# A change to a kernel

A Trainium2 kernel in raw Bass. Each change is traced through the code before it is run; then its result is given, and at the end why.

## The reference

~~~python
import numpy as np
import jax
import jax.numpy as jnp
def _softmax(x, axis=-1):
    return jax.nn.softmax(x, axis=axis)
def _gelu(x):
    return jax.nn.gelu(x, approximate=True)
def _silu(x):
    return jax.nn.silu(x)
def _sigmoid(x):
    return jax.nn.sigmoid(x)
def _layernorm(x, axis=-1, eps=1e-5):
    m = jnp.mean(x, axis=axis, keepdims=True)
    v = jnp.var(x, axis=axis, keepdims=True)
    return (x - m) / jnp.sqrt(v + eps)
def _scatter_add(tgt, idx, src, axis=0):
    return tgt.at[idx].add(src)
def _segment_sum(src, seg, n):
    return jax.ops.segment_sum(src, seg, n)
kernel_name = 'mk_adj_preln_d1_adj_256_0c8b20'
def setup_inputs(seed: int = 0):
    np.random.seed(seed)
    _w = jnp.asarray
    def _rec_inputs():
        import jax
        import jax.numpy as jnp
        _gk = jax.random.key(seed)
        x = -0.0002928 + 1 * jax.random.normal(jax.random.fold_in(_gk, 1), (8192, 256), jnp.float32)
        _a = jax.random.bernoulli(jax.random.fold_in(_gk, 2), 0.00195312, (8192, 8192))
        adj = _a.astype(jnp.int32)
        return x, adj
    x, adj = _rec_inputs()
    def _L0_gnn_setup():
        import jax, jax.numpy as jnp
        import numpy as np
        N = 16384
        F_IN = 256
        F_OUT = 256
        key = jax.random.key(seed)
        k1, k2, k3 = jax.random.split(key, 3)
        x = jax.random.normal(k1, (N, F_IN), dtype=jnp.float32)
        adj = jax.random.randint(k2, (N, N), 0, 2, dtype=jnp.int32)
        stdv = np.sqrt(6.0 / (2 * F_IN + F_OUT)).astype(np.float32)
        weight = jax.random.uniform(k3, (2 * F_IN, F_OUT), dtype=jnp.float32, minval=-stdv, maxval=stdv)
        bias = jnp.zeros((F_OUT,), dtype=jnp.float32)
        return {'x': x, 'adj': adj, 'weight': weight, 'bias': bias}
    _L0_gnn_all = _L0_gnn_setup()
    _L0_gnn_in = {k: v for k, v in _L0_gnn_all.items() if k in ('weight', 'bias', )}
    del _L0_gnn_all
    return {
        "x": x,
        "adj": adj,
        "L0_gnn_weight": _L0_gnn_in["weight"],
        "L0_gnn_bias": _L0_gnn_in["bias"],
    }
def reference(x, adj, L0_gnn_weight, L0_gnn_bias):
    import jax
    import jax.numpy as jnp
    def _L0_gnn_ref(x, adj, weight, bias):
        import jax, jax.numpy as jnp
        import numpy as np
        N = 16384
        F_IN = 256
        F_OUT = 256
        a = adj.astype(x.dtype)
        deg = jnp.sum(a, axis=1, keepdims=True)
        x1 = a @ x / deg
        n_x = jnp.concatenate([x1, x], axis=1)
        return n_x @ weight + bias
    h = jnp.maximum(_layernorm(x, axis=-1), 0.0)
    x = x + _L0_gnn_ref(h, adj, L0_gnn_weight, L0_gnn_bias)
    return x
_drawn_inputs = setup_inputs
def setup_inputs(seed=0):
    import zlib
    import numpy as np
    out = dict(_drawn_inputs(seed))
    spreads = {'L0_gnn_bias': (0.0, 0.1)}
    factors = {}
    for name, (base, spread) in spreads.items():
        noise = np.random.default_rng([zlib.crc32(name.encode()), seed]).standard_normal(out[name].shape)
        drawn = base * np.exp(spread * noise) if base else spread * noise
        out[name] = jnp.asarray(drawn.astype(out[name].dtype))
    for name, factor in factors.items():
        out[name] = (out[name] * factor).astype(out[name].dtype)
    return out
~~~

## The kernel

This version passes the check below. Lines that stand in the diff are not repeated here, as marked.

~~~python
import concourse.bass as bass
from concourse import mybir
from contextlib import ExitStack
def graph_layer_kernel(nc: bass.Bass, x: bass.AP, adj: bass.AP, weight: bass.AP, bias: bass.AP, out: bass.AP):
    fp32, fp16, bf16 = mybir.dt.float32, mybir.dt.float16, mybir.dt.bfloat16
    i32, u32 = mybir.dt.int32, mybir.dt.uint32
    ALU = mybir.AluOpType
    ACT = mybir.ActivationFunctionType
    P = 128
    N, F = x.shape
    FO = weight.shape[1]
    Q = 4
    K = P // Q
    NT = N // P
    PAIRS = NT // 2
    C = N // Q
# ... lines 17 to 32 stand in the diff
            return ctx.enter_context(nc.sbuf_tensor(name, shape, dt))
        def ps(name, shape, dt):
# ... lines 35 to 57 stand in the diff
        wrec = sb("wrec", [P, 1], fp32)
        wscale = sb("wscale", [P, 1], fp32)
        unscale = sb("unscale", [P, 1], fp32)
        ident = sb("ident", [P, P], fp16)
        fold = sb("fold", [P, P], bf16)
        gmask = sb("gmask", [P, 3, Q], fp32)
        rowsum = sb("rowsum", [P, 2, Q], fp32)
        rest = sb("rest", [P, 2, Q], fp32)
        sumparts = sb("sumparts", [P, 2, 3, Q], bf16)
        zero = sb("zero", [P, Q], fp32)
        degq = sb("degq", [P, 3 * Q], fp32)
        deg = sb("deg", [P, 1], fp32)
        rdeg = sb("rdeg", [P, 2], fp32)
        stats = sb("stats", [P, 2, XB, 6], fp32)
        mv = sb("mv", [P, NB, XB, 2], fp32)
        var = sb("var", [P, NB, XB], fp32)
        mneg = sb("mneg", [P, NB, XB], fp32)
        std = sb("std", [P, NB, XB], fp32)
        r0 = sb("r0", [P, NB, XB], fp32)
# ... lines 77 to 90 stand in the diff
        stats_v = sem("stats_v")
        std_ready = sem("std_ready")
        recip_ready = sem("recip_ready")
# ... lines 94 to 104 stand in the diff
        deg_done = sem("deg_done")
        deg_read = sem("deg_read")
        deg_sum = sem("deg_sum")
        rdeg_ready = sem("rdeg_ready")
# ... lines 109 to 125 stand in the diff
                eng.wait_ge(s, v)
        def load_adj(eng, t, e, h, quadrants):
            for q in quadrants:
                eng.dma_start(stage[K * q:K * q + K, e, h, :, :],
                              adj_v[t, e, q, :, 2 * h:2 * h + 2, :]).then_inc(staged[e][h], 16)
        block = ctx.enter_context(nc.Block())
# ... lines 132 to 142 stand in the diff
                    load_adj(sp, t, e, h, quadrants)
            def load_xt(t):
                after(sp, fin_done, t * 2)
# ... lines 146 to 172 stand in the diff
                for g in range(Q):
                    sp.dma_start(out_v[PAIRS - 1, g, :, e, :], res[K * g:K * g + K, e, :]).then_inc(last_sent, 16)
            sp.wait_ge(last_sent, 2 * 16 * Q)
        @block.gpsimd
        def _(pool):
            made = [0]
            def step(ins):
                made[0] += 1
                ins.then_inc(cstep, 1)
                pool.wait_ge(cstep, made[0])
            step(pool.memset(ident[:, :], 0.0))
            step(pool.memset(fold[:, :], 0.0))
            step(pool.memset(gmask[:, :, :], 0.0))
            step(pool.memset(zero[:, :], 0.0))
            for m, d in [(ident, 0)] + [(fold, d) for d in range(1 - Q, Q)]:
                step(pool.affine_select(out=m[:, :], in_=m[:, :], compare_op=ALU.not_equal, fill=1.0,
                                        base=-K * d, pattern=[[-1, P]], channel_multiplier=1))
            for g in range(Q):
                last = pool.memset(gmask[K * g:K * g + K, :, g], 1.0)
            last.then_inc(consts, 1)
            def norm_scale(b):
                pool.wait_ge(recip_ready, b + 1)
                step(pool.tensor_tensor(r1[:, b], r0[:, b], r0[:, b], ALU.mult))
                step(pool.tensor_tensor(r1[:, b], r1[:, b], var[:, b], ALU.mult))
# ... lines 197 to 207 stand in the diff
                n = t * 8 + 4 * e
                rows, left, parts = rowsum[:, e], rest[:, e], sumparts[:, e]
                pool.tensor_tensor(parts[:, 0], rows, zero[:, :], ALU.add).then_inc(split_step, 1)
                pool.wait_ge(split_step, n + 1)
                pool.tensor_tensor(left, rows, parts[:, 0], ALU.subtract).then_inc(split_step, 1)
                pool.wait_ge(split_step, n + 2)
                pool.tensor_tensor(parts[:, 1], left, zero[:, :], ALU.add).then_inc(split_step, 1)
                pool.wait_ge(split_step, n + 3)
# ... lines 216 to 238 stand in the diff
            def send(t):
# ... lines 240 to 253 stand in the diff
        def _(act):
# ... lines 255 to 267 stand in the diff
                after(act, group_done, t * 8 + (4 * e + g - 1))
                if g == 0:
                    after(act, sums_split, t * 2 + (e - 1))
                nc.scalar.activation(cast[:, g % 2], stage[:, e, g // 2, g % 2], ACT.Copy,
                                     accum_out=rowsum[:, e, g:g + 1]).then_inc(cast_done, 1)
# ... lines 273 to 285 stand in the diff
            def tile(t, e, loading=True):
                cast_group(t, e, 0)
                cast_group(t, e, 1)
                scale_low(t - 1, e)
                if loading:
# ... lines 291 to 309 stand in the diff
                tile(t, 0)
                tile(t, 1)
            tile(PAIRS - 1, 0, loading=False)
# ... lines 313 to 319 stand in the diff
            def step(ins):
# ... lines 321 to 342 stand in the diff
                    after(dve, agg_done, t * 2 + (e - 1))
                nc.vector.transpose(adjT[:, e, :, g, :], cast32[:, g % 2].rearrange("p (t k) -> p t k", k=K))\
                  .then_inc(group_done, 1)
            def degree(t, e):
                dve.wait_ge(deg_done, t * 2 + (e + 1))
                nc.vector.tensor_tensor(degq[:, :], p_deg[:, 0:3 * Q], gmask[:, :, :].rearrange("p a g -> p (a g)"),
                                        ALU.mult).then_inc(deg_read, 1)
                dve.wait_ge(deg_read, t * 2 + (e + 1))
# ... lines 351 to 430 stand in the diff
            def degree(t, e):
                pe.wait_ge(sums_split, t * 2 + (e + 1))
# ... lines 433 to 507 stand in the diff
    import numpy as _np
    import concourse.bacc as _bacc
    from concourse import mybir as _mybir
    from concourse.bass_utils import run_bass_kernel_spmd as _run
    nc = _bacc.Bacc("TRN2", target_bir_lowering=False, num_devices=1)
    arrays, args = {}, []
    for name in _INS:
        a = _np.ascontiguousarray(inputs[name])
        arrays[f"in_{name}_dram"] = a
        args.append(nc.dram_tensor(f"in_{name}_dram", a.shape, _mybir.dt.from_np(a.dtype), kind="ExternalInput").ap())
    for i, (shape, dtype) in enumerate(_OUTS):
        dt = _mybir.dt.from_np(_np.dtype(dtype))
        args.append(nc.dram_tensor(f"out_{i}_dram", shape, dt, kind="ExternalOutput").ap())
    graph_layer_kernel(nc, *args)
    r = _run(nc, [arrays], core_ids=[0])
    return r.results[0]["out_0_dram"]
~~~

## The check

Each version is built for the chip and then run in the instruction-level simulator with its race detector on. The run must end, and the outputs must be finite and agree with the reference within bounds. A version can fail by a data race, a semaphore race, a deadlock, NaN or inf, wrong values, a read of memory that it has not written, or a refusal by the build. The simulator fills memory that was never written with NaN and refuses most reads of bytes that still belong to an earlier tile.

## Change 1, to the kernel above

~~~diff
--- before.py
+++ after.py
@@ -17,16 +17,20 @@
     FC = F // P
     SCALE = 2.0 ** 11
     EPS = 1e-5
-    XB = 8
+    XB = 4
     NB = NT // XB
-    NX = 3
-    ORDER = [('x', 3), ('adj', 0), ('x', 4), ('adj', 1), ('x', 5), ('x', 6), ('adj', 2), ('x', 7), ('adj', 3)]
-    WITH = [[], [0, 1], [], [2, 3], [], [4, 5], [6, 7], []]
-    assert Q == 4 and F == 256 and FO == 256 and F * SCALE ** 2 < 65504 ** 2 and len(WITH) == NB
+    STATS, NORM, RELU, HIGH, LOW, TRANS, EVAC, AGG = 7, 5, 4, 3, 2, 1, -1, -8
+    STEPS = range(-STATS, PAIRS - EVAC)
+    CAST_AT = {0: 0, 2: 1, 4: 2, 6: 3, 22: 4, 24: 5, 29: 6, 31: 7}
+    DEG_AT = 10
+    ORDER = [('x', b) for b in range(1, 6)] + [('adj', 0), ('x', 6), ('x', 7), ('adj', 1)] + \
+            [('x', b) for b in range(8, NB)]
+    assert Q == 4 and F == 256 and FO == 256 and F * SCALE ** 2 < 65504 ** 2 and NB == 16
     adj_v = adj.rearrange("(g t k e) (q c) -> t e q k g c", g=Q, k=K, e=2, q=Q)
-    xt_v = x.rearrange("(g t k e) f -> t g k e f", g=Q, k=K, e=2)
+    xt_v = out.rearrange("(g t k e) f -> t g k e f", g=Q, k=K, e=2)
     out_v = out.rearrange("(g t k e) f -> t g k e f", g=Q, k=K, e=2)
     xb_v = x.rearrange("(g b t k e) f -> b g k t (e f)", g=Q, b=NB, k=K, e=2)
+    z_v = out.rearrange("(g b t k e) f -> b g k t (e f)", g=Q, b=NB, k=K, e=2)
     ctx = ExitStack()
     with ctx:
         def sb(name, shape, dt):
@@ -35,23 +39,24 @@
             return ctx.enter_context(nc.psum_tensor(name, shape, dt))
         def sem(name):
             return ctx.enter_context(nc.semaphore(name))
-        hparts = sb("hparts", [P, NT, 2 * F], fp16)
+        gparts = sb("gparts", [P, NT, 2 * F], fp16)
         stage = sb("stage", [P, 2, 2, 2, C], i32)
         cast = sb("cast", [P, 2, C], fp16)
         adjT = sb("adjT", [P, 2, PAIRS, Q, K], u32)
-        work = sb("work", [P, NX * XB * F], fp32)
-        xwork = work[:, :].rearrange("p (n t f) -> p n t f", n=NX, t=XB)
-        xadj = adjT[:, 1].rearrange("p t g k -> p (t g k)").bitcast(fp32).rearrange("p (n t f) -> p n t f", n=2, t=XB)
-        xb = [xwork[:, b] for b in range(NX)] + [xadj[:, 0], xadj[:, 1]] + [xwork[:, b] for b in range(NX)]
+        xlast = sb("xlast", [P, 4 * XB * F], fp32)
+        work = sb("work", [P, 8 * F], fp32)
+        regions = [adjT[:, 1].rearrange("p t g k -> p (t g k)").bitcast(fp32)] + \
+                  [stage[:, 1, h].rearrange("p g c -> p (g c)").bitcast(fp32) for h in range(2)] + [xlast[:, :]]
+        xb = [r.rearrange("p (n t f) -> p n t f", n=4, t=XB)[:, i] for r in regions for i in range(4)]
+        wsb = xlast[:, 3 * XB * F:].rearrange("p (c s f) -> p c s f", c=FC, s=2)
+        hf = work[:, :].rearrange("p (n t f) -> p n t f", n=4, t=2)
         xt = work[:, 0:2 * F].rearrange("p (n f) -> p n f", n=2)
         res = work[:, 2 * F:4 * F].rearrange("p (n f) -> p n f", n=2)
-        aggp = work[:, 4 * F:6 * F].bitcast(fp16).rearrange("p (n a f) -> p n a f", n=2, a=2)
-        tsb = work[:, 6 * F:10 * F].bitcast(fp16).rearrange("p (n c a m) -> p n c a m", n=2, c=2 * FC, a=2)
-        low = work[:, 10 * F:11 * F]
-        aggf = work[:, 11 * F:12 * F]
-        wsb = sb("wsb", [P, 2 * FC, FO], fp32)
+        low = work[:, 4 * F:5 * F]
+        aggf = work[:, 5 * F:6 * F]
+        hT = sb("hT", [P, 2, 2, FC, 2, P], fp16)
+        wparts = sb("wparts", [P, 2, FC, 2 * FO], fp16)
         biasb = sb("biasb", [P, 2, FO], fp32)
-        wparts = sb("wparts", [P, 2 * FC, 2, FO], fp16)
         wmax = sb("wmax", [P, 1], fp32)
         wtop = sb("wtop", [P, 1], fp32)
         wpow = sb("wpow", [P, 1], fp32)
@@ -77,14 +82,16 @@
         r1 = sb("r1", [P, NB, XB], fp32)
         rs = sb("rs", [P, NB, XB], fp32)
         nb = sb("nb", [P, NB, XB], fp32)
-        p_agg = [ps(f"p_agg{i}", [P, 2 * F], fp32) for i in range(2)]
-        p_t = [ps(f"p_t{i}", [P, 2 * FC, 2, P], fp16) for i in range(2)]
-        p_out = [ps(f"p_out{i}", [P, 512], fp32) for i in range(2)]
+        p_agg0 = ps("p_agg0", [P, 2 * F], fp32)
         p_deg = ps("p_deg", [P, 512], fp32)
+        p_t = [ps(f"p_t{i}", [P, 2, FC, 2, P], fp16) for i in range(2)]
+        p_gz = [ps(f"p_gz{i}", [P, 2, 2 * FO], fp32) for i in range(2)]
+        p_agg = [p_agg0, p_gz[0][:, 0]]
         adj16 = adjT[:, :, :, :, :].bitcast(fp16).rearrange("p s t g (k e) -> p s t (g k) e", e=2)
         cast32 = cast[:, :, :].bitcast(u32)
         x_in = [sem(f"x_in{b}") for b in range(NB)]
         w_in = sem("w_in")
+        bias_in = sem("bias_in")
         staged = [[sem(f"staged{e}{h}") for h in range(2)] for e in range(2)]
         consts = sem("consts")
         cstep = sem("cstep")
@@ -94,11 +101,20 @@
         wmax_ready = sem("wmax_ready")
         wtop_ready = sem("wtop_ready")
         wscale_ready = sem("wscale_ready")
+        w_scaled = sem("w_scaled")
+        w_high = sem("w_high")
         w_ready = sem("w_ready")
         norm_ready = sem("norm_ready")
         relu_done = sem("relu_done")
         high_done = sem("high_done")
         h_ready = sem("h_ready")
+        hT_done = sem("hT_done")
+        hT_ready = sem("hT_ready")
+        gz_done = sem("gz_done")
+        g_high = sem("g_high")
+        z_done = sem("z_done")
+        g_ready = sem("g_ready")
+        z_sent = [sem(f"z_sent{r}") for r in range(4)]
         cast_done = sem("cast_done")
         group_done = sem("group_done")
         sums_split = sem("sums_split")
@@ -109,17 +125,13 @@
         agg_done = sem("agg_done")
         low_ready = sem("low_ready")
         agg_sum = sem("agg_sum")
-        agg_high = sem("agg_high")
-        agg_ready = sem("agg_ready")
-        t_done = sem("t_done")
-        t_ready = sem("t_ready")
-        out_done = sem("out_done")
         fin_done = sem("fin_done")
         xt_in = sem("xt_in")
         xt_ready = sem("xt_ready")
         sent = sem("sent")
         last_sent = sem("last_sent")
         split_step = sem("split_step")
+        wstep = sem("wstep")
         vstep = sem("vstep")
         def after(eng, s, v):
             if not isinstance(v, int) or v > 0:
@@ -132,11 +144,16 @@
         @block.sync
         def _(sp):
             def load_x(b):
-                if b >= NX + 2:
-                    sp.wait_ge(h_ready, b - NX - 1)
+                if b == NB - 1:
+                    sp.wait_ge(w_ready, 1)
                 for g in (0, 2, 1, 3):
                     sp.dma_start(xb[b][K * g:K * g + K].rearrange("p (t e) f -> p t (e f)", e=2),
                                  xb_v[b, g]).then_inc(x_in[b], 16)
+            def store_z(b):
+                sp.wait_ge(z_done, 2 * b + 2)
+                for g in (0, 2, 1, 3):
+                    sp.dma_start(z_v[b, g], xb[b][K * g:K * g + K].rearrange("p (t e) f -> p t (e f)", e=2))\
+                      .then_inc(z_sent[b // 4], 16)
             def load_tile(t, e, quadrants=(0, 1)):
                 for h in range(2):
                     sp.wait_ge(cast_done, t * 8 + (4 * e + 2 * h + 2 - 8))
@@ -146,27 +163,31 @@
                 for g in range(Q):
                     sp.dma_start(xt[K * g:K * g + K], xt_v[t, g]).then_inc(xt_in, 16)
             load_x(0)
-            load_x(1)
-            load_x(2)
+            for s in range(2):
+                sp.dma_start(wsb[:, :, s, :], weight.rearrange("(s c p) f -> s p c f", s=2, p=P)[s]).then_inc(w_in, 16)
             for kind, i in ORDER:
                 if kind == "x":
                     load_x(i)
                 else:
-                    load_adj(sp, 0, i // 2, i % 2, (0, 2, 1, 3))
-            sp.dma_start(wsb[:, :, :], weight.rearrange("(c p) f -> p c f", p=P)).then_inc(w_in, 16)
+                    load_adj(sp, 0, 0, i, (0, 2, 1, 3))
             for e in range(2):
-                sp.dma_start(biasb[:, e], bias.rearrange("(a f) -> a f", a=1).broadcast_to([P, FO])).then_inc(w_in, 16)
+                sp.dma_start(biasb[:, e], bias.rearrange("(a f) -> a f", a=1).broadcast_to([P, FO]))\
+                  .then_inc(bias_in, 16)
+            for b in range(NB):
+                store_z(b)
+                if b in (8, 12):
+                    h = (b - 8) // 4
+                    sp.wait_ge(z_sent[h + 1], 4 * 16 * Q)
+                    load_adj(sp, 0, 1, h, (0, 2, 1, 3))
             load_tile(1, 0, (0, 2, 1, 3))
+            for r in range(4):
+                sp.wait_ge(z_sent[r], 4 * 16 * Q)
+            load_xt(0)
             load_tile(1, 1, (0, 2, 1, 3))
-            sp.wait_ge(h_ready, NB)
-            load_xt(0)
-            load_tile(2, 0)
-            load_tile(2, 1)
-            with sp.Fori(3, PAIRS) as t:
+            with sp.Fori(2, PAIRS) as t:
                 load_tile(t, 0)
-                load_xt(t - 2)
                 load_tile(t, 1)
-            load_xt(PAIRS - 2)
+                load_xt(t - 1)
             load_xt(PAIRS - 1)
             for e in range(2):
                 sp.wait_ge(fin_done, NT - 1 + e)
@@ -197,11 +218,10 @@
                 step(pool.tensor_scalar(r1[:, b], r1[:, b], -0.5 * SCALE, 1.5 * SCALE, ALU.mult, ALU.add))
                 step(pool.tensor_tensor(rs[:, b], r1[:, b], r0[:, b], ALU.mult))
                 pool.tensor_tensor(nb[:, b], mneg[:, b], rs[:, b], ALU.mult).then_inc(norm_ready, 1)
-            def low_part(b):
-                pool.wait_ge(high_done, b + 1)
-                hp = hparts[:, XB * b:XB * b + XB, :]
-                pool.tensor_tensor(hp[:, :, F:2 * F], xb[b], hp[:, :, 0:F],
-                                   ALU.subtract).then_inc(h_ready, 1)
+            def low_part(q):
+                pool.wait_ge(high_done, q + 1)
+                gp = gparts[:, 2 * q:2 * q + 2]
+                pool.tensor_tensor(gp[:, :, F:2 * F], hf[:, q % 4], gp[:, :, 0:F], ALU.subtract).then_inc(h_ready, 1)
             def split_sums(t, e):
                 pool.wait_ge(cast_done, t * 8 + (4 * e + 4))
                 after(pool, deg_done, t * 2 + (e - 1))
@@ -216,23 +236,17 @@
                 pool.tensor_tensor(left, left, parts[:, 1], ALU.subtract).then_inc(split_step, 1)
                 pool.wait_ge(split_step, n + 4)
                 pool.tensor_tensor(parts[:, 2], left, zero[:, :], ALU.add).then_inc(sums_split, 1)
-            norm_scale(0)
-            for b in range(NB):
-                if b + 1 < NB:
-                    norm_scale(b + 1)
-                low_part(b)
-                if b == 4:
+            for p in STEPS:
+                if p == 1 - STATS:
+                    pool.wait_ge(wmax_ready, 1)
+                    pool.partition_all_reduce(wtop[:, :], wmax[:, :], P, bass.bass_isa.ReduceOp.max)\
+                        .then_inc(wtop_ready, 1)
+                if (p + NORM) % 2 == 0 and 0 <= p + NORM < PAIRS:
+                    norm_scale((p + NORM) // 2)
+                if 0 <= p + LOW < PAIRS:
+                    low_part(p + LOW)
+                if p == DEG_AT:
                     split_sums(0, 0)
-                if b == NB - 1:
-                    split_sums(0, 1)
-            pool.wait_ge(wmax_ready, 1)
-            pool.partition_all_reduce(wtop[:, :], wmax[:, :], P, bass.bass_isa.ReduceOp.max).then_inc(wtop_ready, 1)
-            split_sums(1, 0)
-            pool.wait_ge(wscale_ready, 1)
-            step(pool.tensor_scalar(wsb[:, :, :], wsb[:, :, :], wscale[:, 0:1], None, ALU.mult))
-            step(pool.tensor_copy(wparts[:, :, 0, :], wsb[:, :, :]))
-            pool.tensor_tensor(wparts[:, :, 1, :], wsb[:, :, :], wparts[:, :, 0, :],
-                               ALU.subtract).then_inc(w_ready, 1)
             def add_bias(t):
                 pool.wait_ge(xt_in, t * (16 * Q) + 16 * Q)
                 pool.tensor_tensor(xt[:, :, :], xt[:, :, :], biasb[:, :, :], ALU.add).then_inc(xt_ready, 1)
@@ -240,14 +254,17 @@
                 pool.wait_ge(fin_done, t * 2 + 2)
                 for g in range(Q):
                     pool.dma_start(out_v[t, g], res[K * g:K * g + K]).then_inc(sent, 16)
+            split_sums(0, 1)
+            pool.wait_ge(bias_in, 32)
             add_bias(0)
+            split_sums(1, 0)
             split_sums(1, 1)
+            send(0)
             with pool.Fori(2, PAIRS) as t:
+                add_bias(t - 1)
                 split_sums(t, 0)
-                send(t - 2)
-                add_bias(t - 1)
                 split_sums(t, 1)
-            send(PAIRS - 2)
+                send(t - 1)
             add_bias(PAIRS - 1)
             pool.wait_ge(sent, 16 * Q * (PAIRS - 1))
         @block.scalar
@@ -255,13 +272,23 @@
             def sqrt_var(b):
                 act.wait_ge(stats_v, b + 1)
                 nc.scalar.activation(std[:, b], var[:, b], ACT.Sqrt).then_inc(std_ready, 1)
-            def relu(b, part=range(XB)):
+            def relu(q):
+                b = q // 2
                 act.wait_ge(norm_ready, b + 1)
-                for i in part:
-                    last = nc.scalar.activation(xb[b][:, i], xb[b][:, i], ACT.Relu,
+                after(act, h_ready, q - 3)
+                for e in range(2):
+                    i = 2 * (q % 2) + e
+                    last = nc.scalar.activation(hf[:, q % 4, e], xb[b][:, i], ACT.Relu,
                                                 bias=nb[:, b, i:i + 1], scale=rs[:, b, i:i + 1])
-                if part[-1] == XB - 1:
-                    last.then_inc(relu_done, 1)
+                last.then_inc(relu_done, 1)
+            def copy_hT(q):
+                act.wait_ge(hT_done, q + 1)
+                after(act, gz_done, q - 1)
+                nc.scalar.activation(hT[:, q % 2], p_t[q % 2][:, :, :, :, :], ACT.Copy).then_inc(hT_ready, 1)
+            def high_g(q):
+                act.wait_ge(gz_done, q + 1)
+                nc.scalar.activation(gparts[:, 2 * q:2 * q + 2, 0:F], p_gz[q % 2][:, :, 0:F], ACT.Copy,
+                                     scale=1.0 / (SCALE * F)).then_inc(g_high, 1)
             def cast_group(t, e, g):
                 if g % 2 == 0:
                     act.wait_ge(staged[e][g // 2], t * (16 * Q) + 16 * Q)
@@ -273,13 +300,9 @@
             def scale_low(t, e):
                 act.wait_ge(agg_done, t * 2 + (e + 1))
                 act.wait_ge(rdeg_ready, t * 2 + (e + 1))
-                after(act, agg_ready, t * 2 + e)
+                after(act, agg_sum, t * 2 + e)
                 nc.scalar.activation(low, p_agg[e][:, F:2 * F], ACT.Copy,
                                      scale=rdeg[:, e:e + 1]).then_inc(low_ready, 1)
-            def copy_t(t, e):
-                act.wait_ge(t_done, t * 2 + (e + 1))
-                after(act, out_done, t * 2 + (e - 1))
-                nc.scalar.activation(tsb[:, e], p_t[e][:, :, :, :], ACT.Copy).then_inc(t_ready, 1)
             def load_half(t, e, h):
                 act.wait_ge(cast_done, t * 8 + (4 * e + 2 * h + 2 - 8))
                 load_adj(act, t, e, h, (2, 3))
@@ -291,19 +314,22 @@
                     load_half(t + 1, e, 0)
                 cast_group(t, e, 2)
                 cast_group(t, e, 3)
-                copy_t(t - 1, e)
                 if loading:
                     load_half(t + 1, e, 1)
-            sqrt_var(0)
-            relu(0, range(XB // 2))
-            sqrt_var(1)
-            relu(0, range(XB // 2, XB))
-            for b in range(1, NB):
-                if b + 1 < NB:
-                    sqrt_var(b + 1)
-                relu(b)
-                for i in WITH[b]:
-                    cast_group(0, i // Q, i % Q)
+            for p in STEPS:
+                if (p + NORM) % 2 == 0 and 0 <= p + NORM < PAIRS:
+                    sqrt_var((p + NORM) // 2)
+                if p == -NORM + 1:
+                    act.wait_ge(wscale_ready, 1)
+                    nc.scalar.activation(wsb, wsb, ACT.Copy, scale=wscale[:, 0:1]).then_inc(w_scaled, 1)
+                if 0 <= p + TRANS < PAIRS:
+                    copy_hT(p + TRANS)
+                if 0 <= p + EVAC < PAIRS:
+                    high_g(p + EVAC)
+                if 0 <= p + RELU < PAIRS:
+                    relu(p + RELU)
+                if p in CAST_AT:
+                    cast_group(0, CAST_AT[p] // Q, CAST_AT[p] % Q)
             tile(1, 0)
             tile(1, 1)
             with act.Fori(2, PAIRS - 1) as t:
@@ -313,7 +339,6 @@
             tile(PAIRS - 1, 1, loading=False)
             for e in range(2):
                 scale_low(PAIRS - 1, e)
-                copy_t(PAIRS - 1, e)
         @block.vector
         def _(dve):
             steps = [0]
@@ -321,22 +346,36 @@
                 steps[0] += 1
                 ins.then_inc(vstep, 1)
                 dve.wait_ge(vstep, steps[0])
-            def norm_stats(b):
-                dve.wait_ge(x_in[b], 16 * Q)
-                for i in range(XB):
+            def norm_stats(q):
+                b = q // 2
+                if q % 2 == 0:
+                    dve.wait_ge(x_in[b], 16 * Q)
+                for i in range(2 * (q % 2), 2 * (q % 2) + 2):
                     last = nc.vector.bn_stats(stats[:, b % 2, i], xb[b][:, i])
                 step(last)
-                for i in range(XB):
-                    last = nc.vector.bn_aggr(mv[:, b, i], stats[:, b % 2, i])
-                step(last)
-                nc.vector.tensor_scalar(var[:, b], mv[:, b, :, 1], EPS, None, ALU.add).then_inc(stats_v, 1)
-                step(nc.vector.tensor_scalar(mneg[:, b], mv[:, b, :, 0], -1.0, None, ALU.mult))
+                if q % 2 == 1:
+                    for i in range(XB):
+                        last = nc.vector.bn_aggr(mv[:, b, i], stats[:, b % 2, i])
+                    step(last)
+                    nc.vector.tensor_scalar(var[:, b], mv[:, b, :, 1], EPS, None, ALU.add).then_inc(stats_v, 1)
+                    step(nc.vector.tensor_scalar(mneg[:, b], mv[:, b, :, 0], -1.0, None, ALU.mult))
             def recip_std(b):
                 dve.wait_ge(std_ready, b + 1)
                 nc.vector.reciprocal(r0[:, b], std[:, b]).then_inc(recip_ready, 1)
-            def high_part(b):
-                dve.wait_ge(relu_done, b + 1)
-                nc.vector.tensor_copy(hparts[:, XB * b:XB * b + XB, 0:F], xb[b]).then_inc(high_done, 1)
+            def high_part(q):
+                dve.wait_ge(relu_done, q + 1)
+                nc.vector.tensor_copy(gparts[:, 2 * q:2 * q + 2, 0:F], hf[:, q % 4]).then_inc(high_done, 1)
+            def make_z(q):
+                dve.wait_ge(gz_done, q + 1)
+                z = xb[q // 2][:, 2 * (q % 2):2 * (q % 2) + 2]
+                nc.vector.scalar_tensor_tensor(out=z, in0=p_gz[q % 2][:, :, FO:2 * FO], scalar=unscale[:, 0:1],
+                                               in1=z, op0=ALU.mult, op1=ALU.add).then_inc(z_done, 1)
+            def low_g(q):
+                dve.wait_ge(g_high, q + 1)
+                gp = gparts[:, 2 * q:2 * q + 2]
+                nc.vector.scalar_tensor_tensor(out=gp[:, :, F:2 * F], in0=p_gz[q % 2][:, :, 0:F],
+                                               scalar=1.0 / (SCALE * F), in1=gp[:, :, 0:F],
+                                               op0=ALU.mult, op1=ALU.subtract).then_inc(g_ready, 1)
             def transpose_group(t, e, g):
                 dve.wait_ge(cast_done, t * 8 + (4 * e + g + 1))
                 if g == 0:
@@ -351,80 +390,80 @@
                 nc.vector.reduce_sum(deg[:, :], degq[:, :], axis=mybir.AxisListType.X).then_inc(deg_sum, 1)
                 dve.wait_ge(deg_sum, t * 2 + (e + 1))
                 nc.vector.reciprocal(rdeg[:, e:e + 1], deg[:, :]).then_inc(rdeg_ready, 1)
-            def scale_high(t, e):
+            def finish(t, e):
                 n = t * 2 + (e + 1)
                 dve.wait_ge(low_ready, n)
                 nc.vector.scalar_tensor_tensor(out=aggf, in0=p_agg[e][:, 0:F], scalar=rdeg[:, e:e + 1],
                                                in1=low, op0=ALU.mult, op1=ALU.add).then_inc(agg_sum, 1)
                 dve.wait_ge(agg_sum, n)
-                after(dve, t_done, t * 2 + (e - 1))
-                nc.vector.tensor_copy(aggp[:, e, 0], aggf).then_inc(agg_high, 1)
-                dve.wait_ge(agg_high, n)
-                nc.vector.tensor_tensor(aggp[:, e, 1], aggf, aggp[:, e, 0], ALU.subtract).then_inc(agg_ready, 1)
-            def scale_weight():
-                dve.wait_ge(w_in, 48)
-                nc.vector.tensor_reduce(wmax[:, :], wsb[:, :, :], mybir.AxisListType.XY, ALU.max,
-                                        apply_absolute_value=True).then_inc(wmax_ready, 1)
-            def scale_weight_factors():
+                if e == 0:
+                    dve.wait_ge(xt_ready, t + 1)
+                    after(dve, sent, t * (16 * Q))
+                nc.vector.tensor_tensor(res[:, e], aggf, xt[:, e], ALU.add).then_inc(fin_done, 1)
+            def largest_weight():
+                dve.wait_ge(w_in, 32)
+                nc.vector.tensor_reduce(wmax[:, :], wsb.rearrange("p c s f -> p (c s) f"), mybir.AxisListType.XY,
+                                        ALU.max, apply_absolute_value=True).then_inc(wmax_ready, 1)
+            def scale_factors():
                 dve.wait_ge(wtop_ready, 1)
                 step(nc.vector.tensor_scalar(wtop[:, :], wtop[:, :], 2.0 ** -100, None, ALU.max))
                 step(nc.vector.tensor_scalar(wpow[:, :].bitcast(i32), wtop[:, :].bitcast(i32), 0x7F800000, None,
                                              ALU.bitwise_and))
                 step(nc.vector.reciprocal(wrec[:, :], wpow[:, :]))
-                step(nc.vector.tensor_scalar(unscale[:, :], wpow[:, :], 2.0 ** -14 / SCALE, None, ALU.mult))
-                nc.vector.tensor_scalar(wscale[:, :], wrec[:, :], 2.0 ** 14, None, ALU.mult).then_inc(wscale_ready, 1)
-            def finish(t, e):
-                dve.wait_ge(out_done, t * 2 + (e + 1))
-                if e == 0:
-                    dve.wait_ge(xt_ready, t + 1)
-                    after(dve, sent, t * (16 * Q))
-                nc.vector.scalar_tensor_tensor(out=res[:, e], in0=p_out[e][:, 0:FO], scalar=unscale[:, 0:1],
-                                               in1=xt[:, e], op0=ALU.mult, op1=ALU.add).then_inc(fin_done, 1)
-            def tile(t, e, finishing=True):
+                step(nc.vector.tensor_scalar(wscale[:, :], wrec[:, :], 2.0 ** 14, None, ALU.mult))
+                nc.vector.tensor_scalar(unscale[:, :], wpow[:, :], 2.0 ** -14 / SCALE, None, ALU.mult)\
+                  .then_inc(wscale_ready, 1)
+                step(nc.vector.tensor_scalar(gmask[:, :, :], gmask[:, :, :], wscale[:, 0:1], 1.0 / F,
+                                             ALU.mult, ALU.mult))
+            def split_weight():
+                dve.wait_ge(w_scaled, 1)
+                wp = wparts.rearrange("p a c (s f) -> p a c s f", s=2)
+                nc.vector.tensor_copy(wp[:, 0], wsb).then_inc(w_high, 1)
+                dve.wait_ge(w_high, 1)
+                nc.vector.tensor_tensor(wp[:, 1], wsb, wp[:, 0], ALU.subtract).then_inc(w_ready, 1)
+            def tile(t, e):
                 transpose_group(t, e, 0)
-                scale_high(t - 1, e)
+                finish(t - 1, e)
                 transpose_group(t, e, 1)
                 degree(t - 1 + e, 1 - e)
                 transpose_group(t, e, 2)
                 transpose_group(t, e, 3)
-                if finishing:
-                    finish(t - 2 + e, 1 - e)
             dve.wait_ge(consts, 1)
-            norm_stats(0)
-            recip_std(0)
-            norm_stats(1)
-            for b in range(NB):
-                if b + 1 < NB:
-                    recip_std(b + 1)
-                if b + 2 < NB:
-                    norm_stats(b + 2)
-                high_part(b)
-                for i in WITH[b]:
-                    if i == Q:
-                        degree(0, 0)
-                        dve.wait_ge(h_ready, NX + 2)
-                    transpose_group(0, i // Q, i % Q)
-            scale_weight()
-            tile(1, 0, finishing=False)
-            scale_weight_factors()
+            for p in STEPS:
+                if p == 1 - STATS:
+                    largest_weight()
+                if p == 3 - STATS:
+                    scale_factors()
+                if p == 5 - STATS:
+                    split_weight()
+                if 0 <= p + EVAC < PAIRS:
+                    make_z(p + EVAC)
+                    low_g(p + EVAC)
+                if 0 <= p + HIGH < PAIRS:
+                    high_part(p + HIGH)
+                if 0 <= p + STATS < PAIRS:
+                    norm_stats(p + STATS)
+                if (p + NORM) % 2 == 0 and 0 <= p + NORM < PAIRS:
+                    recip_std((p + NORM) // 2)
+                if p in CAST_AT:
+                    if CAST_AT[p] == Q:
+                        dve.wait_ge(z_sent[0], 4 * 16 * Q)
+                    transpose_group(0, CAST_AT[p] // Q, CAST_AT[p] % Q)
+                if p == DEG_AT + 2:
+                    degree(0, 0)
+            tile(1, 0)
             tile(1, 1)
-            tile(2, 0)
-            tile(2, 1)
-            with dve.Fori(3, PAIRS) as t:
+            with dve.Fori(2, PAIRS) as t:
                 tile(t, 0)
                 tile(t, 1)
-            T = PAIRS
-            scale_high(T - 1, 0)
-            degree(T - 1, 1)
-            finish(T - 2, 1)
-            scale_high(T - 1, 1)
-            finish(T - 1, 0)
-            finish(T - 1, 1)
+            finish(PAIRS - 1, 0)
+            degree(PAIRS - 1, 1)
+            finish(PAIRS - 1, 1)
         @block.tensor
         def _(pe):
             def products(e, tiles):
                 for j in tiles:
-                    last = nc.tensor.matmul(p_agg[e][:, :], adj16[:, e, j // 2, :, j % 2], hparts[:, j, :],
+                    last = nc.tensor.matmul(p_agg[e][:, :], adj16[:, e, j // 2, :, j % 2], gparts[:, j, :],
                                             start=(j == 0), stop=(j == NT - 1))
                 if tiles[-1] == NT - 1:
                     last.then_inc(agg_done, 1)
@@ -433,75 +472,60 @@
                 after(pe, deg_read, t * 2 + e)
                 nc.tensor.matmul(p_deg[:, 0:3 * Q], fold[:, :], sumparts[:, e].rearrange("p a g -> p (a g)"),
                                  start=True, stop=True).then_inc(deg_done, 1)
-            def transpose_h(t, e):
-                after(pe, t_ready, t * 2 + (e - 1))
-                for c in range(FC):
-                    for part in range(2):
-                        nc.tensor.transpose(p_t[e][:, FC + c, part, :],
-                                            hparts[:, t * 2 + e, part * F + c * P:part * F + (c + 1) * P],
-                                            ident[:, :])
-            def transpose_agg(t, e):
-                pe.wait_ge(agg_ready, t * 2 + (e + 1))
-                for c in range(FC):
-                    for part in range(2):
-                        last = nc.tensor.transpose(p_t[e][:, c, part, :], aggp[:, e, part, c * P:(c + 1) * P],
-                                                   ident[:, :])
-                last.then_inc(t_done, 1)
-            def weigh(t, e):
-                pe.wait_ge(t_ready, t * 2 + (e + 1))
-                after(pe, fin_done, t * 2 + (e - 1))
-                terms = [(c, a, b) for c in range(2 * FC) for a, b in ((0, 0), (1, 0), (0, 1))]
-                for n, (c, a, b) in enumerate(terms):
-                    last = nc.tensor.matmul(p_out[e][:, 0:FO], tsb[:, e, c, a, :], wparts[:, c, b, :],
-                                            start=(n == 0), stop=(n == len(terms) - 1))
-                last.then_inc(out_done, 1)
-            def first_weigh():
-                pe.wait_ge(w_ready, 1)
-                weigh(0, 0)
-            def tile(t, e, work):
+            def transpose_h(q):
+                pe.wait_ge(h_ready, q + 1)
+                after(pe, hT_ready, q - 1)
+                for e in range(2):
+                    for c in range(FC):
+                        for part in range(2):
+                            last = nc.tensor.transpose(
+                                p_t[q % 2][:, e, c, part, :],
+                                gparts[:, 2 * q + e, part * F + c * P:part * F + (c + 1) * P], ident[:, :])
+                last.then_inc(hT_done, 1)
+            def weigh(q):
+                pe.wait_ge(hT_ready, q + 1)
+                after(pe, g_ready, q - 1)
+                terms = [(c, a, b) for c in range(FC) for a, b in ((0, 0), (1, 0), (0, 1))]
+                for e in range(2):
+                    for n, (c, a, b) in enumerate(terms):
+                        last = nc.tensor.matmul(p_gz[q % 2][:, e], hT[:, q % 2, e, c, a, :], wparts[:, b, c, :],
+                                                start=(n == 0), stop=(n == len(terms) - 1))
+                last.then_inc(gz_done, 1)
+            def tile(t, e, degrees):
                 pe.wait_ge(group_done, t * 8 + (4 * e + 4))
+                after(pe, agg_sum, t * 2 + (e - 1))
                 at = 0
-                for j, job in work:
+                for j, t_d, e_d in degrees:
                     products(e, range(at, j))
-                    job()
+                    degree(t_d, e_d)
                     at = j
                 products(e, range(at, NT))
-            def steady(t, e, last=False):
-                tile(t, e, [(20, lambda: transpose_agg(t - 1 + e, 1 - e)),
-                            (44, lambda: weigh(t - 1 + e, 1 - e)),
-                            (50, lambda: transpose_h(t, e))] +
-                     [(56, lambda: degree(t + e, 1 - e))] * (not last))
+            def steady(t, e):
+                tile(t, e, [(56, t + e, 1 - e)])
             pe.wait_ge(consts, 1)
-            pe.wait_ge(group_done, Q)
-            for b in range(NB - 2):
-                pe.wait_ge(h_ready, b + 1)
-                products(0, range(XB * b, XB * b + XB))
-                if b == 4:
+            for p in range(-TRANS, PAIRS - AGG):
+                if 0 <= p + TRANS < PAIRS:
+                    transpose_h(p + TRANS)
+                if p == 0:
+                    pe.wait_ge(w_ready, 1)
+                if 0 <= p < PAIRS:
+                    weigh(p)
+                if p == DEG_AT + 1:
                     degree(0, 0)
-            pe.wait_ge(group_done, 2 * Q)
-            products(1, range(XB))
-            degree(0, 1)
-            for b in (NB - 2, NB - 1):
-                pe.wait_ge(h_ready, b + 1)
-                products(0, range(XB * b, XB * b + XB))
-                if b == NB - 2:
-                    products(1, range(XB, 3 * XB))
-            products(1, range(3 * XB, NT))
-            transpose_h(0, 0)
-            transpose_h(0, 1)
-            tile(1, 0, [(8, lambda: degree(1, 0)), (16, lambda: transpose_agg(0, 0)), (40, first_weigh),
-                        (44, lambda: transpose_agg(0, 1)), (58, lambda: degree(1, 1)),
-                        (60, lambda: transpose_h(1, 0))])
-            tile(1, 1, [(4, lambda: weigh(0, 1)), (20, lambda: transpose_agg(1, 0)),
-                        (44, lambda: weigh(1, 0)), (50, lambda: transpose_h(1, 1)),
-                        (56, lambda: degree(2, 0))])
+                q = p + AGG
+                if q == 0:
+                    pe.wait_ge(group_done, Q)
+                if 0 <= q < PAIRS:
+                    pe.wait_ge(g_ready, q + 1)
+                    products(0, [2 * q, 2 * q + 1])
+            tile(0, 1, [(8, 0, 1), (56, 1, 0)])
+            steady(1, 0)
+            steady(1, 1)
             with pe.Fori(2, PAIRS - 1) as t:
                 steady(t, 0)
                 steady(t, 1)
             steady(PAIRS - 1, 0)
-            steady(PAIRS - 1, 1, last=True)
-            transpose_agg(PAIRS - 1, 1)
-            weigh(PAIRS - 1, 1)
+            tile(PAIRS - 1, 1, [])
 _INS = ['x', 'adj', 'L0_gnn_weight', 'L0_gnn_bias']
 _OUTS = [((8192, 256), 'float32')]
 def kernel(**inputs):
~~~

### Trace

1. Hunks in diff order.
 - Constants: XB 8→4, NB=16, stage offsets, STEPS = -7..32, CAST_AT. `xt_v` now views `out`, and `z_v` is new.
 - SBUF: `gparts`, `xlast`, `work` (8F), `hT`, `wparts`. `xb` lies in adjT[:,1], stage[:,1,0], stage[:,1,1], xlast (4 blocks each). `wsb` lies in the last quarter of xlast; `hf` shares `work` with xt/res/low/aggf.
 - PSUM: p_agg0, p_deg, two p_t, two p_gz; `p_agg[1]` aliases `p_gz[0][:, 0]`.
 - Semaphores: the h→g→z pipeline, z_sent[4], bias_in, w_scaled, w_high.
 - SP: z stores, adj loads behind z_sent. Pool: per-pair low part. ACT: copy_hT, high_g. DVE: make_z, low_g, split_weight, finish. PE: transpose_h, weigh, new tile.

2. Space. Main SBUF buffers: gparts 65536, stage 65536, cast 8192, adjT 32768, xlast 16384, work 8192, hT 4096, wparts 4096, biasb 2048, ident+fold 512, in all 207360. Small ones: stats 192, mv 512, seven [NB,XB] 1792, about 260 others; total about 210116. The Trainium skill gives about 208 KiB usable, 212992. The old main sum is also 207360 and old stats was 384, so the new total is smaller than the passing one. PSUM: 1+1+2+4 = 8 banks, and each p_gz[:, e] of 512 fp32 fills one bank.

3. Weights. Does load_x(15) overwrite `wsb`? `if b == NB - 1: sp.wait_ge(w_ready, 1)` stands first, and w_ready comes after the last read of wsb. w_in reaches 32 only when both loads are complete. ACT scales after wscale_ready, and DVE splits after w_scaled. Is `unscale` ordered before make_z, now that it is not in a step? It increments wscale_ready, ACT waits on that before w_scaled, and DVE waits on w_scaled. gmask is rescaled in a step at p=-4, before degree at p=12.

4. Arithmetic. h carries 2^11 and w carries wscale. high_g divides by 2^11·256, giving g·wscale/256. By Cauchy it is below 16·16·2^15/256 = 2^15, so fp16 holds it. gmask carries wscale/256, hence rdeg = 256/(deg·wscale), and aggf is the true mean of g. z = x + psum·2^-14·wpow/2^11 is x + h@W_x. Bias is added to xt, and finish adds aggf. low_g gives psum·s minus high, the correct sign. Weight rows (s c p) put s=0 (aggregate half) in columns 0:256. Values agree with the reference.

5. hf slots. relu(4) writes slot 0 and waits h_ready ≥ 1, so low_part(0) is done, and that waited on high_done. For relu(31), h_ready ≥ 28 covers low_part(27). The slot rule holds.

6. Transposes. transpose_h(2) rewrites p_t[0] after hT_ready ≥ 1; copy_hT(2) rewrites hT[0] after gz_done ≥ 1. weigh(2) rewrites p_gz[0] after g_ready ≥ 1, and low_g(0) waited g_high 1. make_z(0) precedes low_g(0) on VectorE, a strict FIFO queue. The 5-D copy has four free dims (2,2,2,128), all contiguous, within the 4-D pattern. gparts high is overwritten only after gz_done, past PE's transposes and the pool's read.

7. xb reuse. adjT[:,1] holds blocks 0..3; DVE's group 4 at p=22 waits z_sent[0] ≥ 256, all 16 DMAs. stage[:,1,0] holds 4..7 and its adj load waits z_sent[1] ≥ 256 after store_z(8); stage[:,1,1] likewise with z_sent[2] after store_z(12). Every z_sent wait asks for the full total, so no partial increments are trusted.

8. `out` as scratch. load_xt(0) follows waits for all four z_sent, so the DRAM reads find finished z. The xt bytes overlap hf, but z_done 32 is downstream of h_ready 32. A later out_v[t] store follows fin_done, which follows the xt load of the same t.

9. Pipeline deadlock, middle p=10. DVE make_z(9) needs gz_done 10 from PE step 9; that weigh needs copy_hT(9) from ACT step 8 and low_g(8) from DVE step 9. low_g(9) needs ACT high_g(9) at step 10, behind copy_hT(11), behind PE transpose_h(11), behind low_part(11) at pool step 9, behind high_part(11) at DVE step 8. All point backwards. First trips: pool p=-6 waits wmax from DVE p=-6, DVE p=-4 waits wtop, ACT p=-4 waits wscale. ACT p=22 needs staged[1][0], whose SP load waits only on z_done 18 (DVE step 18) and DMA completion.

10. Hand-over. PE p=39 takes g_ready 32, so p_gz[0][:,0] has no reader left when tile(0,1) starts. degree(0,1) at j=8 needs sums_split 2, which pool gives right after STEPS. degree(1,0) at j=56 needs cast_done 12, group_done 10, finish(0,0), xt_ready 1; finish(0,0) needs only agg_done 1, degree(0,0) and load_xt(0). steady(1,0) waits agg_sum 1 before rewriting p_agg[0].

11. Steady state, t=2. finish(1,0) needs xt_ready 2: SP load_xt(1) follows load_tile(2,1), which waits cast_done 16, already in tile(1,1). fin_done 2 is from finish(0,·). send(0) gives sent 64. At t=31: load_xt(31) and add_bias(31) follow the loops, send reaches t=30 so sent reaches 31·64, and finish(31,0) asks that value. Final scale_low(31,0) needs rdeg_ready 63 from DVE tile(31,1). The counts close.

12. PSUM sharing. make_z(q) on VectorE and high_g(q) on ScalarE both start on `gz_done, q + 1` and read p_gz[q%2] in both banks, at columns 256:512 and 0:256. Does anything order them? Nothing does: low_g waits on g_high, but make_z precedes that wait. The Trainium skill states that two engines on one bank × quadrant collide, two reads included, so on the chip this is a real hazard. Both sides are reads of disjoint bytes, though, so neither result depends on their order. The check named is a simulator with a race detector, and whether its bank-conflict rule reaches read against read is not established by the printed lines. This stays open.

13. New operands. scalar_tensor_tensor takes one PSUM tensor and one SBUF tensor; pool touches no PSUM; matmuls are 512 wide in one bank. `wparts.rearrange` is called directly on the tensor, a form the language allows.

14. Weighing. Data flow, reuse, counts and scaling all close. The riskiest new memory reuse, adj over x blocks, is closed by `sp.wait_ge(z_sent[h + 1], 4 * 16 * Q)`. The one remaining threat is the unordered pair of reads in step 12, which would appear as a bank conflict at the first pair if reads count. A pass is forecast, with B as the alternative.

Verdict before the run: it passes the check (chance of passing: 64 in 100).

### Result

The version failed with a data race.

~~~text
PsumBankConflict: PSUM bank conflict (core 0): Activation READ(p_gz0) and the earlier DVE READ(p_gz0) both use PSUM bank 4, partitions 0-31, and nothing orders them: the earlier instruction is DVE instruction #58 and engine Activation is only synchronized with DVE instructions through #55.
Prior Instruction I-1394 : DVE TensorScalarPtr wait:S[gz_done]>=1 out=[dt.float32@adjT_set+4096:[[8192, 128], [1, 512]]] in=[dt.float32@p_gz0_set+256:[[1024, 128], [512, 2], [1, 256]], dt.float32@unscale_set:[[1, 128], [1, 1]], dt.float32@adjT_set+4096:[[8192, 128], [1, 512]]] op0=AluOpType.mult reverse0=False op1=AluOpType.add reverse1=False apply_transpose=False is_tensor_scalar_addr=False is_scalar_tensor_tensor=True is_tensor_tensor_scan=False negate_second_output=False  update:S[z_done]++1
Current Instruction I-794 : ACT Activation wait:S[gz_done]>=1 out=[dt.float16@gparts_set:[[32768, 128], [512, 2], [1, 256]]] in=[dt.float32@p_gz0_set:[[1024, 128], [512, 2], [1, 256]], 0, 0.0000019073486328125, 0] func=ActivationFunctionType.Copy  update:S[g_high]++1
~~~

## Trying a fix

Step 12 found this pair: Activation's `high_g` READ and DVE's `make_z` READ (DVE #58) of `p_gz0`, bank 4, Activation synchronized only through #55. This repair orders the reads; waiting in `make_z` merely advances the `g_high` wait that `low_g` makes next.

~~~diff
--- before.py
+++ after.py
@@ -368,4 +368,5 @@
             def make_z(q):
                 dve.wait_ge(gz_done, q + 1)
+                dve.wait_ge(g_high, q + 1)
                 z = xb[q // 2][:, 2 * (q % 2):2 * (q % 2) + 2]
                 nc.vector.scalar_tensor_tensor(out=z, in0=p_gz[q % 2][:, :, FO:2 * FO], scalar=unscale[:, 0:1],
~~~

Every `make_z(q)` now follows `high_g(q)`, and `low_g(q)` follows on VectorE; `weigh(q + 2)` waits for that `low_g`, so later pairs are ordered too. `high_g(q)` needs no `z_done` of pair q, so no cycle arises. No semaphore count or space changes. The remaining risk is a fault after the first pair, in the reuse of `xb`, the hand-over or the loops, which this stop hid; their waits appear to close. Chance of passing: 82 in 100.

The patched version passed the check.

The run confirms that ordering the two reads is enough, and the faults feared behind the first stop did not show; the patched version was not run on a chip. The patch cures the fault. It gives up the overlap of `make_z(q)` with `high_g(q)`. The same wait in `low_g` is now redundant, and so is the `gz_done` wait in `make_z`, since `high_g` made it already.

## Why change 1 failed

The deciding rule is in the Trainium skill: two engines on one bank and quadrant collide, reads against reads included. Before the change the two-engine reads of `p_agg[e]` were chained by `low_ready`, while `p_out` and `p_t` each had one reading engine. A run on a chip would be harmed when the reads overlap: `PSUM_COLLISION`, status 1004 and mostly wrong read data. This kernel on a chip is not run.

The trace in hindsight. Step 12 found the exact pair and cited the right rule, then discounted it: "whether its bank-conflict rule reaches read against read is not established by the printed lines. This stays open." Its statement that "neither result depends on their order" misses the point: the harm comes when the reads overlap in time, not from which comes first.

The check runs with a race detector and lists a data race among the failures, and no semaphore stands between the two reads on any schedule. Together with the rule that step 12 cited, that made a data race the likelier forecast. Step 14 then weighed a certain unordered pair as a mere threat.

Step 6 checked the `p_gz` reuse but looked only at PE against its readers, not at reader against reader. The kernel before the change chained its own two-engine reads, `scale_low` and `scale_high` on `p_agg[e]`, a contrast that no step drew.

The sums in step 2 and the figures in step 4 recount correctly. Step 9 miscounts once: `after(pe, g_ready, q - 1)` makes `weigh(9)` wait for `g_ready` 8, which is `low_g(7)` from DVE step 8, not `low_g(8)` from step 9. That wait still points backwards, so the step's conclusion stands, and the patched version ran to the end. Step 10 says that `finish(0,0)` "needs only agg_done 1, degree(0,0) and load_xt(0)", which is too short a list: its `low_ready` wait is met by `scale_low(0, 0)`, which stands behind `cast_group(1, 0, 0)` and `cast_group(1, 0, 1)` on ACT and so behind the adjacency load for `t = 1`, and its `xt_ready` wait is met by `add_bias(0)`, which stands behind `split_sums(0, 1)` and the `bias_in` wait on Pool. These waits close as well.

To carry over. When a change lets two engines access one PSUM bank and quadrant, reading or writing, check that a semaphore or a chain of them orders the accesses. For two readers a shared wait on the producer does not order them, and disjoint columns do not help.
